# A change to a kernel

A Trainium2 kernel in raw Bass. Each change is traced through the code before it is run; then its result is given, and at the end why.

## The inputs

From the reference program:

~~~python
kernel_name = 'mk_seq_postln_d1_jaxref_r8_30e129'
~~~

The reference program's inputs, by name, type and shape:

~~~text
L0_attn_x: float32 [16, 512, 128]
L0_attn_w_qkv: float32 [128, 384]
L0_attn_b_qkv: float32 [384]
L0_attn_w_proj: float32 [128, 128]
L0_attn_b_proj: float32 [128]
L0_ffn_attn_nw: float32 [128]
L0_ffn_attn_nb: float32 [128]
L0_ffn_wg: float32 [128, 8]
L0_ffn_inter_w: float32 [8, 128, 512]
L0_ffn_inter_b: float32 [8, 512]
L0_ffn_output_w: float32 [8, 512, 128]
L0_ffn_output_b: float32 [8, 128]
L0_ffn_res_inter_w: float32 [128, 512]
L0_ffn_res_inter_b: float32 [512]
L0_ffn_res_output_w: float32 [512, 128]
L0_ffn_res_output_b: float32 [128]
L0_ffn_res_coef: float32 [128, 2]
~~~

## The kernel

This version passes the check below. Parts that the changes do not touch are left out, as marked.

~~~python
from contextlib import ExitStack
import concourse.bass as bass
from concourse import mybir
F32 = mybir.dt.float32
F32R = mybir.dt.float32r
BF16 = mybir.dt.bfloat16
U32 = mybir.dt.uint32
ALU = mybir.AluOpType
ACT = mybir.ActivationFunctionType
AX = mybir.AxisListType
P = 128
LN_EPS = 1e-5
GATE_LN_EPS = 1e-12
def build(nc, x_tok, x_T, w_attn, b_proj, small, inter_w, output_w, res_w, res_out_w, res_out_b, consts, tokens,
          out):
    NB, T, D = x_tok.shape
    J = T // P
    E, _, I = inter_w.shape
    IC = I // P
    S = NB * T
# ... lines 21 to 29 left out
    def moments(ve, stats, mom, var, steps, done):
        ve.tensor_reduce(mom[:, :, 0:2], stats[:].rearrange("p j (h f) -> p j f h", h=2)[:, :, 1:3], AX.X, ALU.add)\
            .then_inc(steps, 1)
        ve.tensor_tensor(mom[:, :, 2], stats[:, :, 1], stats[:, :, 4], ALU.subtract).then_inc(steps, 1)
        ve.wait_ge(steps, done + 2)
        ve.scalar_tensor_tensor(var[:], mom[:, :, 2], 0.25, mom[:, :, 2], ALU.mult, ALU.mult).then_inc(steps, 1)
        ve.wait_ge(steps, done + 3)
        ve.scalar_tensor_tensor(var[:], mom[:, :, 1], 1.0 / D, var[:], ALU.mult, ALU.add).then_inc(steps, 1)
    with ExitStack() as ctx:
        def sb(name, shape, dt=F32):
            return ctx.enter_context(nc.sbuf_tensor(name, shape, dt))
        def sem(name):
            return ctx.enter_context(nc.semaphore(name))
# ... lines 43 to 50 left out
        bproj_row = sb("bproj_row", [1, D])
# ... lines 52 to 55 left out
        ones_row = sb("ones_row", [2, P])
        bias_rows = sb("bias_rows", [P, D])
        bv_b = sb("bv_b", [P, P])
        expo = sb("expo", [P, 3 * J])
        aH = sb("aH", [P, D], F32R)
        aL = sb("aL", [P, D], F32R)
        c_z = sb("c_z", [P, 1])
        w_vp = sb("w_vp", [P, D])
        b_vp = sb("b_vp", [P, D])
# ... lines 65 to 74 left out
        psum = [ctx.enter_context(nc.psum_tensor(f"bank{i}", [P, 512], F32)) for i in range(8)]
# ... lines 76 to 125 left out
        def res_low(ve, b, u):
            ve.wait_ge(xH_ready, b + 1)
            wait(ve, in2_done, IC * (b - 1))
            ve.tensor_tensor(xL[:, u], kept_T[:, b], xH[:, u].bitcast(F32), ALU.subtract).then_inc(xL_ready, 1)
# ... lines 130 to 137 left out
        def res_gelu(act, b, u, c):
            act.wait_ge(in2_done, IC * b + c + 1)
            wait(act, out2_done, b - 1)
            act.activation(h2[:, u, c], psum[c][:], ACT.Gelu_apprx_tanh, bias=res_bias[:, c:c + 1])\
                .then_inc(h2_ready, 1)
        def res_down(pe, b, u, k, j):
# ... lines 144 to 146 left out
            for c in range(IC):
                if j == 0:
                    pe.wait_ge(h2_ready, IC * b + c + 1)
                mm = pe.matmul(R, h2[:, u, c, j * P:(j + 1) * P], res_out[:, c], start=False,
                               stop=(c == IC - 1), skip_group_check=True)
# ... lines 152 to 155 left out
        def near_down(pe, b, u, j):
            pe.wait_ge(bias_set, b + j + 1)
            for c in range(IC):
                if j == 0:
                    pe.wait_ge(h2_ready, IC * b + c + 1)
                mm = pe.matmul(near_bank(j), h2[:, u, c, j * P:(j + 1) * P], res_out[:, c], start=False,
                               stop=(c == IC - 1), skip_group_check=True)
            mm.then_inc(near_done, 1)
        def last_down(pe, b, u, j):
# ... lines 165 to 168 left out
            for c in range(IC):
                mm = pe.matmul(R, h2[:, u, c, j * P:(j + 1) * P], res_out[:, c], start=False,
                               stop=(c == IC - 1), skip_group_check=True)
# ... lines 172 to 206 left out
        def scatter(po, b, u, blocks):
            po.wait_ge(slot_ready, b + 1)
            for j in blocks:
# ... lines 210 to 213 left out
        def attention():
# ... lines 215 to 235 left out
            loc = sb("loc", [P, 2, J])
            slo = sb("slo", [P, 2, J])
            qk_loaded = sem("qk_loaded")
            vp_loaded = sem("vp_loaded")
            vecs_loaded = sem("vecs_loaded")
            table_set = sem("table_set")
            table_in = sb("table_in", [P, 1])
            emptied = sem("emptied")
            empty_set = sem("empty_set")
            tok_loaded = sem("tok_loaded")
            tok_set = sem("tok_set")
            zero_set = sem("zero_set")
            prep = sem("prep")
            prep_g = sem("prep_g")
            prep_mm = sem("prep_mm")
            prep_w = sem("prep_w")
            consts_loaded = sem("consts_loaded")
            res_w_loaded = sem("res_w_loaded")
            xt_loaded = [sem(f"xt_loaded{i}") for i in range(2)]
            x_loaded = [sem(f"x_loaded{i}") for i in range(2)]
            xtH_ready = sem("xtH_ready")
            xtL_ready = sem("xtL_ready")
            xb_ready = sem("xb_ready")
# ... lines 259 to 264 stand in the diff
            t_done = sem("t_done")
            pv_done = sem("pv_done")
            oT_ready = sem("oT_ready")
            proj_done = sem("proj_done")
            rinv_ready = sem("rinv_ready")
            stats_ready = sem("stats_ready")
            mom_step = sem("mom_step")
            vq_ready = sem("vq_ready")
            rs_ready = sem("rs_ready")
            nb_ready = sem("nb_ready")
            xn_ready = sem("xn_ready")
            xnT_done = sem("xnT_done")
            xnT_ready = sem("xnT_ready")
            logit_done = sem("logit_done")
            gate_step = sem("gate_step")
            mask_ready = sem("mask_ready")
            gex_ready = sem("gex_ready")
            rank_done = sem("rank_done")
            slot_step = sem("slot_step")
            coef_step = sem("coef_step")
            scale_ready = sem("scale_ready")
            GS = 8
            SS = 4
            CS = 6
            V_DMAS = 2
            def real(b):
                return not isinstance(b, int) or 0 <= b < NB
            def schedule(eng, step):
                for i in range(NB):
                    step(i, i % 2)
# ... lines 295 to 300 stand in the diff
                    wait(sp, pv_done, b - 1)
                    sp.dma_start(x_in[:, u].rearrange("p j d -> p (j d)"),
                                 x_tok.rearrange("b (p j) d -> p b (j d)", j=J)[:, bass.ds(b, 1)])\
                        .then_inc(x_loaded[u], 16)
                sp.dma_start(w_raw[:, 0:2].rearrange("p n d -> p (n d)"), w_attn[:, 0:2 * D]).then_inc(qk_loaded, 16)
                load_xt(0, 0)
                load_xt(1, 1)
                sp.dma_start(w_raw[:, 2:4].rearrange("p n d -> p (n d)"), w_attn[:, 2 * D:4 * D])\
                    .then_inc(vp_loaded, 16)
                load_x(0, 0)
                sp.dma_start(tok_t[:], tokens).then_inc(tok_loaded, 16)
                sp.dma_start(res_raw[:], res_w).then_inc(res_w_loaded, 16)
                sp.dma_start(res_out[:], res_out_w.rearrange("(c p) d -> p c d", p=P)).then_inc(res_loaded, 16)
                sp.dma_start(bias_rows[:], res_out_b[0:1].broadcast_to([P, D])).then_inc(bias_loaded, 16)
                load_xt(2, 0)
                slots_z = slots_dram.rearrange("(q p m r) d -> q p m (r d)", q=4, p=P, r=J)
                moe_z = moe_dram.rearrange("(q p m r) d -> q p m (r d)", q=4, p=P, r=J)
                def step(i, u):
                    v = 1 - u
                    if real(i + 3):
                        load_xt(i + 3, v)
                    if real(i + 1):
                        load_x(i + 1, v)
                    if i < 2:
                        sp.wait_ge(empty_set, 3)
                        for q in (2 * i, 2 * i + 1):
                            sp.dma_start(slots_z[q], empty_t[:].rearrange("p (a j) d -> p a (j d)", a=1)
                                         .broadcast_to([P, S // (4 * P * J), J * RW])).then_inc(emptied, 16)
                    if 4 <= i < 8:
                        sp.dma_start(moe_z[i - 4], zero_t[:].rearrange("p (a n) -> p a n", a=1)
                                     .broadcast_to([P, S // (4 * P * J), J * D])).then_inc(moe_zeroed, 16)
                schedule(sp, step)
                load_weights(sp, 0, 0)
                load_weights(sp, 1, 1)
                for k in range(2):
                    sp.wait_ge(scattered[k], 16 * J * NB // 2)
                load_tile(sp, 0, 0)
                load_tile(sp, 1, 1)
            def tensor(pe):
                def keep_busy(n):
                    for _ in range(n):
                        pe.matmul(psum[7][:, 0:P], ones_b[:], ones_b[:], start=True, stop=True)
                pe.wait_ge(prep, 1)
                keep_busy(22)
                pe.wait_ge(qk_loaded, 16)
                pe.matmul(psum[0][:, 0:D], w_raw[:, 0], w_raw[:, 1], start=True, stop=True).then_inc(prep_mm, 1)
                pe.wait_ge(vecs_loaded, 16 * V_DMAS)
# ... lines 348 to 356 stand in the diff
                        pe.matmul(psum[j][:], zL[:, u, q], xtH[:, u], start=False, stop=False)
                        pe.matmul(psum[j][:], zH[:, u, q], xtL[:, u], start=False, stop=True)\
                            .then_inc(scores_done, 1)
                def values(b, u, blocks):
                    if blocks[0] == 0:
                        pe.wait_ge(x_loaded[u], (b // 2 + 1) * 16)
                        pe.wait_ge(probT_ready, J * (b + 1))
                        wait(pe, r1_ready, J * b)
                    for k in blocks:
                        mm = pe.matmul(psum[6][:], x_in[:, u, k], probT[:, u, k], start=(k == 0), stop=(k == J - 1))
                    if blocks[-1] == J - 1:
                        mm.then_inc(pv_done, 1)
                def rank(b, u):
                    pe.wait_ge(mask_ready, b + 1)
                    pe.wait_ge(gate_step, GS * b + 7)
                    R = psum[7][:, 0:J * E].rearrange("p (j e) -> p j e", j=J)
                    pe.matmul(R, upper_b[:], msum[:, u:u + 1].broadcast_to([P, J, E]),
                              start=True, stop=False, skip_group_check=True)
                    pe.matmul(R, ones_b[:], tsum[:, u:u + 1].broadcast_to([P, J, E]),
                              start=False, stop=False, skip_group_check=True)
                    for k in range(J - 1):
                        mm = pe.matmul(R[:, k + 1:J], ident_b[:],
                                       maskb[:, u, k:k + 1, :].broadcast_to([P, J - 1 - k, E]),
                                       start=False, stop=(k == J - 2), skip_group_check=True)
                    mm.then_inc(rank_done, 1)
                def project(b, u):
                    pe.wait_ge(xtL_ready, b + 1)
                    wait(pe, prob_ready, J * (b - 1) + 1)
                    pe.matmul(psum[0][:], aH[:], xtH[:, u], start=True, stop=False)
                    pe.matmul(psum[0][:], aL[:], xtH[:, u], start=False, stop=False)
                    pe.matmul(psum[0][:], aH[:], xtL[:, u], start=False, stop=True).then_inc(z_done, 1)
                def turn_xn(b, u):
                    pe.wait_ge(xn_ready, J * (b + 1))
                    wait(pe, slot_step, SS * (b - 1) + 1)
                    for j in range(J):
                        mm = pe.transpose(psum[7][:, j * P:(j + 1) * P], rows[:, b, j, 0:D], ident)
                    mm.then_inc(xnT_done, 1)
                def turn_probs(b, u, blocks):
                    for j in blocks:
                        pe.wait_ge(prob_ready, J * b + j + 1)
                        wait(pe, probT_ready, J * b + j - 1)
                        for k in range(J):
                            mm = pe.matmul(psum[4 + j % 2][:, k * P:(k + 1) * P],
                                           prob[:, j, k * P:(k + 1) * P], ident, is_transpose=True,
                                           start=(k == 0), stop=(k == J - 1), skip_group_check=True)
                        mm.then_inc(t_done, 1)
                def out_proj(b, u):
                    pe.wait_ge(oT_ready, b + 1)
                    for j in range(J):
                        mm = pe.matmul(psum[6][:, j * D:(j + 1) * D], oT[:, j * P:(j + 1) * P], w_vp[:],
                                       start=(j == 0), stop=(j == J - 1), skip_group_check=True)
                    mm.then_inc(proj_done, 1)
                def logits(b, u):
                    pe.wait_ge(xnT_ready, b + 1)
                    for j in range(J):
# ... lines 412 to 434 stand in the diff
                        scores(i, u, range(J))
                    if real(i - 1):
                        values(i - 1, v, range(J))
                    if i > 0 and real(i + 1):
                        project(i + 1, v)
                    if i == 3:
                        pe.wait_ge(prep, 10)
                    if real(i - 3):
                        rank(i - 3, v)
                    if real(i):
                        turn_probs(i, u, (0,))
                    if real(i - 2):
                        turn_xn(i - 2, u)
                    if real(i - 1):
                        out_proj(i - 1, v)
                    if real(i):
                        turn_probs(i, u, (1,))
                    if real(i - 2):
# ... lines 453 to 467 stand in the diff
                rank(NB - 3, 1)
                values(NB - 1, 1, (1, 2, 3))
                turn_xn(NB - 2, 0)
                out_proj(NB - 1, 1)
                logits(NB - 2, 0)
                pe.wait_ge(prob_ready, J * NB)
                for c in range(IC):
                    res_up(pe, 0, 0, c)
                rank(NB - 2, 0)
                res_up(pe, 1, 1, 0)
                res_up(pe, 1, 1, 1)
                turn_xn(NB - 1, 1)
                res_up(pe, 1, 1, 2)
                logits(NB - 1, 1)
                res_up(pe, 1, 1, 3)
                pe.wait_ge(res_loaded, 16)
                pe.wait_ge(prep_w, 3)
                pe.wait_ge(probT_ready, J * NB)
                res_down(pe, 0, 0, 0, 0)
                rank(NB - 1, 1)
                for j in range(1, J):
                    res_down(pe, 0, 0, 0, j)
                for c in range(IC):
                    res_up(pe, 2, 0, c)
                    res_down(pe, 1, 1, 1, c)
                res_down(pe, 2, 0, 2, 0)
            def scalar(act):
                act.dma_start(vecs[:], small).then_inc(vecs_loaded, 16)
                act.dma_start(bproj_row[:], b_proj.rearrange("(a d) -> a d", a=1)).then_inc(vecs_loaded, 16)
                act.wait_ge(prep, 1)
                act.activation(table_in[:], ones_b[:, 0:1], ACT.Copy).then_inc(table_set, 1)
                def x_high(b, u):
                    act.wait_ge(xt_loaded[u], (b // 2 + 1) * 16)
                    wait(act, scores_done, J * (b - 1))
                    act.activation(xtH[:, u], xt_in[:, u], ACT.Copy).then_inc(xtH_ready, 1)
                def z_high(b, u):
                    act.wait_ge(z_done, b + 1)
# ... lines 505 to 512 stand in the diff
                            wait(act, rinv_ready, b - 1)
                        act.activation(prob[:, j], psum[j][:], ACT.Exp, bias=nmax[:, u, j:j + 1],
                                       accum_out=rsum[:, u, j:j + 1]).then_inc(prob_ready, 1)
                def normalise(b, u):
                    act.wait_ge(nb_ready, b + 1)
                    for j in range(J):
                        act.activation(rows[:, b, j, 0:D], r1[:, u, j], ACT.Identity, bias=nb[:, u, j:j + 1],
                                       scale=rs[:, u, 0, j:j + 1]).then_inc(xn_ready, 1)
                def gate_exp(b, u):
                    act.wait_ge(gate_step, GS * b + 4)
                    wait(act, coef_step, CS * (b - 1))
                    act.activation(gex[:, u], lgd[:, u], ACT.Exp).then_inc(gex_ready, 1)
                def o_copy(b, u):
                    act.wait_ge(pv_done, b + 1)
                    wait(act, proj_done, b)
                    act.activation(oT[:], psum[6][:], ACT.Copy).then_inc(oT_ready, 1)
                def xnT_copy(b, u):
                    act.wait_ge(xnT_done, b + 1)
                    act.activation(kept_T[:, b], psum[7][:], ACT.Identity, bias=ln_b, scale=ln_w).then_inc(xnT_ready, 1)
                def probT_copy(b, u, j):
                    act.wait_ge(t_done, J * b + j + 1)
                    wait(act, pv_done, b - 1)
                    act.activation(probT[:, u, :, j * P:(j + 1) * P],
                                   psum[4 + j % 2][:].rearrange("p (k q) -> p k q", k=J), ACT.Copy)\
# ... lines 537 to 547 stand in the diff
                probT_copy(0, 0, 2)
                probT_copy(0, 0, 3)
# ... lines 550 to 556 stand in the diff
                        normalise(i - 2, u)
                    if real(i - 1):
                        o_copy(i - 1, v)
                    if real(i + 2):
                        x_high(i + 2, u)
                    if real(i + 1):
                        z_high(i + 1, v)
                    if real(i - 2):
                        xnT_copy(i - 2, u)
                    if real(i):
                        for j in range(J):
                            probT_copy(i, u, j)
                    if i >= NB - 2:
                        res_high(act, i - (NB - 2), i - (NB - 2))
                for i in range(1, NB):
                    step(i, i % 2)
                normalise(NB - 2, 0)
                gate_exp(NB - 3, 1)
                act.wait_ge(bias_loaded, 16)
                bias_in(act, 0, 0)
                bias_in(act, 1, 1)
                o_copy(NB - 1, 1)
                xnT_copy(NB - 2, 0)
                for c in range(IC):
                    res_gelu(act, 0, 0, c)
                normalise(NB - 1, 1)
                xnT_copy(NB - 1, 1)
                res_high(act, 2, 0)
                bias_in(act, 2, 2)
                for c in range(IC):
                    res_gelu(act, 1, 1, c)
                gate_exp(NB - 2, 0)
                gate_exp(NB - 1, 1)
                res_keep(act, 0)
                for c in range(IC):
                    res_gelu(act, 2, 0, c)
                res_keep(act, 1)
            def vector(ve):
                ve.memset(ones_b[:], 1.0).then_inc(prep, 1)
                ve.memset(ones_row[:], 1.0).then_inc(prep, 1)
# ... lines 597 to 613 stand in the diff
                    ve.scalar_tensor_tensor(zL[:, u], psum[7 if b == 1 else 0][:], c_z[:], zH[:, u].bitcast(F32),
                                            ALU.add, ALU.subtract).then_inc(zL_ready, 1)
                def row_max(b, u, j):
                    ve.wait_ge(scores_done, J * b + j + 1)
                    wait(ve, prob_ready, J * (b - 2) + j + 1)
                    ve.tensor_reduce(nmax[:, u, j:j + 1], psum[j][:], AX.X, ALU.max, negate=True)\
                        .then_inc(max_ready, 1)
                def norm_bias(b, u):
                    ve.wait_ge(rs_ready, b + 1)
                    wait(ve, xn_ready, J * (b - 1))
                    ve.scalar_tensor_tensor(nb[:, u], mom[:, :, 0], -0.5, rs[:, u, 0], ALU.mult, ALU.mult)\
                        .then_inc(nb_ready, 1)
                def gate_sums(b, u):
                    ve.wait_ge(gex_ready, b + 1)
                    wait(ve, coef_step, CS * b)
                    ve.tensor_reduce(gsum[:, 0], gex[:, u, :, 0:E], AX.X, ALU.add).then_inc(coef_step, 1)
                    ve.tensor_reduce(gsum[:, 1], gex[:, u, :, E:NG], AX.X, ALU.add).then_inc(coef_step, 1)
                    ve.wait_ge(coef_step, CS * b + 2)
                    ve.reciprocal(grec[:], gsum[:]).then_inc(coef_step, 1)
                def rank_pick(b, u):
                    R = psum[7][:, 0:J * E].rearrange("p (j e) -> p j e", j=J)
                    ve.wait_ge(rank_done, b + 1)
                    wait(ve, slot_step, SS * b)
                    ve.tensor_tensor(lsel[:], R, maskb[:, u], ALU.mult).then_inc(slot_step, 1)
                    ve.wait_ge(slot_step, SS * b + 1)
                    wait(ve, coef_step, CS * (b - 1))
                    ve.tensor_reduce(loc[:, u], lsel[:], AX.X, ALU.add).then_inc(slot_step, 1)
                def slot_base(b, u):
                    ve.wait_ge(slot_step, SS * b + 2)
                    ve.scalar_tensor_tensor(slo[:, 0], cm[:, u], -float(CAP), loc[:, u], ALU.mult, ALU.add)\
                        .then_inc(slot_step, 1)
                def slot_kept(b, u):
                    ve.wait_ge(slot_step, SS * b + 3)
                    ve.scalar_tensor_tensor(slo[:, 1], loc[:, u], float(CAP), slo[:, 0], ALU.is_lt, ALU.mult)\
                        .then_inc(slot_step, 1)
                def slot_number(b, u):
                    ve.wait_ge(slot_step, SS * b + 4)
                    ve.tensor_scalar(slot_all[:, b], slo[:, 1], float(S), None, ALU.add).then_inc(slot_ready, 1)
                def gate_coefs(b, u):
                    ve.wait_ge(coef_step, CS * b + 3)
                    ve.tensor_tensor(coef_all[:, bass.ds(b, 1), :, 0:2], gex[:, u, :, E:NG], spread(grec[:, 1], 2),
                                     ALU.mult).then_inc(coef_step, 1)
                def gate_share(b, u):
                    ve.wait_ge(coef_step, CS * b + 4)
                    ve.tensor_tensor(cg[:, u], coefs(b, 1), grec[:, 0], ALU.mult).then_inc(coef_step, 1)
                def slot_coef(b, u):
                    ve.wait_ge(coef_step, CS * b + 5)
                    ve.scalar_tensor_tensor(coefs(b, 2), loc[:, u], float(CAP), cg[:, u], ALU.is_lt, ALU.mult)\
# ... lines 662 to 683 left out
                def x_norm(b, u):
# ... lines 685 to 688 left out
                    for j in range(J):
                        ve.scalar_tensor_tensor(r1[:, u, j], psum[6][:, j * D:(j + 1) * D], rinv[:, j:j + 1],
                                                xb[:, u, j], ALU.mult, ALU.add).then_inc(r1_ready, 1)
# ... lines 692 to 700 left out
                    ve.tensor_scalar(vq[:, u, 0:2],
                                     var[:].rearrange("p (a j) -> p a j", a=1).broadcast_to([P, 2, J]),
                                     1.0 + GATE_LN_EPS, GATE_LN_EPS * LN_EPS, ALU.mult, ALU.add)\
                        .then_inc(vq_ready, 1)
                    ve.tensor_scalar(vq[:, u, 2], var[:], 0.25, 0.25 * LN_EPS, ALU.mult, ALU.add)\
# ... lines 706 to 710 left out
                def gate(b, u):
# ... lines 712 to 718 left out
                    ve.tensor_reduce(gmx[:, 1], L[:, :, E:NG], AX.X, ALU.max).then_inc(gate_step, 1)
                    after(1)
                    wait(ve, gex_ready, b - 1)
                    ve.tensor_tensor(lgd[:, u, :, 0:E], L[:, :, 0:E], spread(gmx[:, 0], E), ALU.subtract)\
                        .then_inc(gate_step, 1)
                    after(2)
                    ve.tensor_tensor(lgd[:, u, :, E:NG], L[:, :, E:NG], spread(gmx[:, 1], 2), ALU.subtract)\
                        .then_inc(gate_step, 1)
                    after(3)
                    ve.scalar_tensor_tensor(cand[:], lgd[:, u, :, 0:E], 0.0, desc, ALU.is_ge, ALU.mult)\
                        .then_inc(gate_step, 1)
                    after(5)
                    wait(ve, slot_step, SS * (b - 1))
                    ve.tensor_reduce(cm[:, u], cand[:], AX.X, ALU.max).then_inc(gate_step, 1)
                    after(6)
                    wait(ve, rank_done, b - 1)
                    ve.tensor_tensor(maskb[:, u], desc, spread(cm[:, u], E), ALU.is_equal)\
                        .then_inc(mask_ready, 1)
                    ve.wait_ge(mask_ready, b + 1)
                    with nc.allow_low_precision(reason="a sum of four zeros and ones is exact"):
                        ve.tensor_reduce(msum[:, u], maskb[:, u].rearrange("p j e -> p e j"), AX.X, ALU.add)\
                            .then_inc(gate_step, 1)
# ... lines 741 to 751 stand in the diff
                    ve.tensor_copy(upper_b[:], cst[:, P:2 * P]).then_inc(prep, 1)
                    ve.memset(tsum[:, 0], 0.0).then_inc(prep_w, 1)
                    ve.wait_ge(prep_w, 1)
                    ve.wait_ge(res_w_loaded, 16)
                    ve.tensor_copy(resH[:], res_raw[:]).then_inc(prep_w, 1)
                    ve.wait_ge(prep_w, 2)
                    ve.tensor_tensor(resL[:], res_raw[:], resH[:].bitcast(F32), ALU.subtract).then_inc(prep_w, 1)
                def step(i, u):
                    v = 1 - u
# ... lines 761 to 766 stand in the diff
                        gate(i - 3, v)
                    if real(i - 1):
                        row_sums(i - 1, v)
                    if real(i - 3):
                        gate_sums(i - 3, v)
                        slots_and_coefs(i - 3, v)
                    if i == 1:
                        split_weights()
                    if i > 0 and real(i + 1):
                        z_low(i + 1, v)
                    if real(i - 3):
                        slot_coef(i - 3, v)
                    if i == NB - 1:
                        res_low(ve, 0, 0)
                    if real(i - 1):
                        x_norm(i - 1, v)
                schedule(ve, step)
                gate(NB - 3, 1)
                row_sums(NB - 1, 1)
                norm_bias(NB - 2, 0)
                slots(NB - 3, 1)
                res_low(ve, 1, 1)
                coefs_after(NB - 3, 1)
# ... lines 790 to 800 left out
            def gpsimd(po):
# ... lines 802 to 805 left out
                po.memset(expo[:, 0:J], -0.5).then_inc(prep_g, 1)
                po.memset(expo[:, J:2 * J], 0.5).then_inc(prep_g, 1)
                po.memset(expo[:, 2 * J:3 * J], -0.5).then_inc(prep_g, 1)
                po.wait_ge(vecs_loaded, 16 * V_DMAS)
                po.tensor_copy(bv_b[:], b_v.broadcast_to([P, P])).then_inc(prep_g, 1)
                po.wait_ge(prep_g, 4)
                def x_low(b, u):
                    po.wait_ge(xtH_ready, b + 1)
                    wait(po, scores_done, J * (b - 1))
                    po.tensor_tensor(xtL[:, u], xt_in[:, u], xtH[:, u].bitcast(F32), ALU.subtract)\
                        .then_inc(xtL_ready, 1)
                def x_bias(b, u):
                    po.wait_ge(x_loaded[u], (b // 2 + 1) * 16)
                    wait(po, r1_ready, J * (b - 1))
                    po.tensor_tensor(xb[:, u], x_in[:, u],
                                     b_vp[:].rearrange("p (a d) -> p a d", a=1).broadcast_to([P, J, D]),
                                     ALU.add).then_inc(xb_ready, 1)
                def power(b, u):
                    po.wait_ge(vq_ready, 2 * b + 2)
                    wait(po, xn_ready, J * (b - 1))
                    po.tensor_tensor(rs[:, u, 0], vq[:, u, 0], expo[:, 0:J], ALU.pow).then_inc(rs_ready, 1)
                def scale(b, u):
                    wait(po, s_ready, b - 1)
                    po.tensor_tensor(rs[:, u, 1:3], vq[:, u, 1:3],
                                     expo[:, J:3 * J].rearrange("p (a j) -> p a j", a=2), ALU.pow)\
                        .then_inc(scale_ready, 1)
# ... lines 832 to 838 stand in the diff
                    .then_inc(tok_set, 1)
                po.wait_ge(prep, 8)
                def step(i, u):
                    v = 1 - u
                    if real(i - 2):
                        power(i - 2, u)
                        scale(i - 2, u)
                    if real(i):
                        x_bias(i, u)
                    if real(i + 2):
                        x_low(i + 2, u)
                    if real(i - 3):
                        if isinstance(i, int) and i == 3:
                            po.wait_ge(emptied, 64)
                            po.wait_ge(tok_set, 1)
                        scatter(po, i - 3, v, range(J if i < NB - 1 else J - 1))
                schedule(po, step)
                power(NB - 2, 0)
                scatter(po, NB - 4, 0, (J - 1,))
                scatter(po, NB - 3, 1, range(J))
                power(NB - 1, 1)
                scatter(po, NB - 2, 0, range(J))
                scatter(po, NB - 1, 1, range(J))
                scale(NB - 2, 0)
                scale(NB - 1, 1)
                po.wait_ge(s_ready, NB)
            return sync, tensor, scalar, vector, gpsimd
        def experts():
# ... lines 867 to 889 left out
            def tensor(pe):
                def turn(t, k):
                    pe.wait_ge(s_loaded[k % 2], (t // 2 + 1) * 16)
                    wait(pe, sT_ready, t)
                    for j in range(J):
                        mm = pe.matmul(psum[7][:, j * P:(j + 1) * P], s_in[:, t % RING, j, 0:D], ident,
                                       is_transpose=True, start=(j == 0), stop=(j == J - 1), skip_group_check=True)
# ... lines 897 to 917 left out
                def back(t):
                    pe.wait_ge(eT_ready, t + 1)
                    wait(pe, e_ready, t)
                    for j in range(J):
                        mm = pe.matmul(psum[5][:, j * P:(j + 1) * P], eT[:, j * P:(j + 1) * P], ident,
                                       is_transpose=True, start=(j == 0), stop=(j == J - 1), skip_group_check=True)
# ... lines 924 to 942 left out
            def scalar(act):
                def s_norm(t, u):
                    act.wait_ge(sT_done, t + 1)
                    wait(act, sL_ready, t)
                    act.activation(s_f[:], psum[7][:], ACT.Identity, bias=ln_b, scale=ln_w).then_inc(sT_ready, 1)
                def gelu(t, e, k, c):
                    act.wait_ge(in_done, IC * t + c + 1)
                    wait(act, hL_ready, IC * (t - 1) + c + 1)
                    act.activation(h[:, c], psum[c][:], ACT.Gelu_apprx_tanh,
                                   bias=e_bcol[:, e, c:c + 1]).then_inc(h_ready, 1)
                def e_bias(t):
                    act.wait_ge(down_done, IC * (t + 1))
                    wait(act, back_done, t)
                    act.activation(eT[:], psum[4][:], ACT.Identity, bias=e_obcol[:, t // TPE:t // TPE + 1]).then_inc(eT_ready, 1)
# ... lines 957 to 969 left out
                def weigh_kept(b, j):
                    act.activation(rows[:, b, j, 0:D], rows[:, b, j, 0:D], ACT.Copy, scale=coef_all[:, b, j, 3:4])\
# ... lines 972 to 1024 left out
            def vector(ve):
                def prepare(e, w):
                    ve.wait_ge(wiH_ready, e + 1)
                    wait(ve, in_done, IC * TPE * (e - 1))
                    ve.tensor_tensor(wiL[:, w], wi_in[:, w], wiH[:, w].bitcast(F32), ALU.subtract)\
                        .then_inc(wiL_ready, 1)
                def prepare_out(e, w):
                    ve.wait_ge(woH_ready, e + 1)
                    wait(ve, down_done, IC * TPE * (e - 1))
                    ve.tensor_tensor(woL[:, w], wo_in[:, w], woH[:, w].bitcast(F32), ALU.subtract)\
                        .then_inc(woL_ready, 1)
                def s_split(t, u):
# ... lines 1037 to 1040 left out
                    ve.tensor_tensor(sL[:, u], s_f[:], sH[:, u].bitcast(F32), ALU.subtract).then_inc(sL_ready, 1)
                def h_split(t, u, c):
# ... lines 1043 to 1046 left out
                    ve.tensor_tensor(hL[:, u, c], h[:, c], hH[:, u, c].bitcast(F32), ALU.subtract)\
# ... lines 1048 to 1065 left out
        def residual():
# ... lines 1067 to 1125 left out
            def scalar(act):
                def weigh(b, u):
                    wait(act, y1_ready, J * (b - 1))
                    for j in range(J):
                        act.activation(y0[:, u, j], rows[:, b, j, 0:D], ACT.Copy, scale=coef_all[:, b, j, 3:4])\
                            .then_inc(y0_ready, 1)
                def weigh_near():
                    b = NB - 2
                    act.wait_ge(y1_ready, J * (b - 1))
                    for j in range(J):
                        act.activation(y0[:, b % 2, j], rows[:, b, j, 0:D], ACT.Copy, scale=coef_all[:, b, j, 3:4])\
# ... lines 1137 to 1166 left out
                for j in range(J - 1):
                    act.activation(res[:, u, j], y1[:, (NB - 2) % 4, j], ACT.Identity, bias=nb_e[:, j:j + 1],
                                   scale=rs_e[:, j:j + 1]).then_inc(near_normed, 1)
# ... lines 1170 to 1173 left out
            def gpsimd(po):
# ... lines 1175 to 1178 left out
                def norm(b, u):
# ... lines 1180 to 1182 left out
                    for j in range(J):
                        po.tensor_scalar(res[:, u, j], y2[:, u, j], mean2[:, u, j:j + 1], rs2[:, u, j:j + 1],
                                         ALU.subtract, ALU.mult).then_inc(res_ready, 1)
# ... lines 1186 to 1195 left out
                po.tensor_tensor(nb_e[:], neg_e[:, 0:J], rs_e[:, 0:J], ALU.mult).then_inc(nb_e_ready, 1)
                po.wait_ge(ve_e_ready, 2)
                po.tensor_tensor(rs_e[:, SPLIT:], ve_e[:, SPLIT:], expo_e[:, SPLIT:], ALU.pow).then_inc(rs_e_ready, 1)
            def vector(ve):
                def first(b, k):
# ... lines 1201 to 1208 left out
                    for j in range(J):
                        kept = rows[:, b, j, 0:D] if b < EARLY else y0[:, b % 2, j]
                        ve.scalar_tensor_tensor(y1[:, k, j], r[:, j * D:(j + 1) * D], coef_all[:, b, j, 0:1],
                                                kept, ALU.mult, ALU.add).then_inc(y1_ready, 1)
                def second(b, u, k):
                    ve.wait_ge(moe_loaded[k], (b // 4 + 1) * 16)
                    wait(ve, res_ready, J * (b - 1))
                    for j in range(J):
                        ve.wait_ge(y1_ready, J * b + j + 1)
                        ve.scalar_tensor_tensor(y2[:, u, j], moe[:, k, j], coef_all[:, b, j, 2:3], y1[:, k, j],
                                                ALU.mult, ALU.add).then_inc(y2_ready, 1)
                    end(b, u)
                def moe_first(b, u, k):
# ... lines 1222 to 1227 left out
                    for j in range(J):
                        ve.scalar_tensor_tensor(y1[:, k, j], moe[:, k, j], coef_all[:, b, j, 2:3], y0[:, u, j],
                                                ALU.mult, ALU.add).then_inc(moe_added, 1)
                def end_block(b, j):
# ... lines 1232 to 1239 left out
                    ve.scalar_tensor_tensor(y1[:, b % 4, j], r, coef_all[:, b, j, 0:1], y1[:, b % 4, j],
                                            ALU.mult, ALU.add).then_inc(y_e_ready, 1)
                    ve.wait_ge(y_e_ready, n + 1)
                    ve.bn_stats(st_e[:, n], y1[:, b % 4, j]).then_inc(st_e_ready, 1)
                def end_spread(g, first_n, last_n):
# ... lines 1245 to 1247 left out
                    ve.tensor_scalar(neg_e[:, n], mom_e[:, n, 0], -0.5, None, ALU.mult).then_inc(neg_e_ready, 1)
                    ve.wait_ge(mom2_step, MS * (NB - 2 + g) + MS)
                    ve.tensor_scalar(ve_e[:, n], var_e[:, n], LN_EPS, None, ALU.add).then_inc(ve_e_ready, 1)
                def end_norm(b, j, normed):
# ... lines 1252 to 1257 left out
                    ve.tensor_scalar(res[:, u, j], y1[:, b % 4, j], neg_e[:, n:n + 1], rs_e[:, n:n + 1],
                                     ALU.add, ALU.mult).then_inc(normed, 1)
# ... lines 1260 to 1265 left out
                def spread_of(b, u):
                    ve.wait_ge(st2_ready, J * (b + 1))
                    moments(ve, st2, mom2, var2, mom2_step, MS * b)
                    ve.tensor_scalar(mean2[:, u], mom2[:, :, 0], 0.5, None, ALU.mult).then_inc(mean2_ready, 1)
                    ve.wait_ge(mom2_step, MS * b + MS)
                    wait(ve, rs2_ready, b - 1)
                    ve.tensor_scalar(ve2[:, u], var2[:], LN_EPS, None, ALU.add).then_inc(ve2_ready, 1)
# ... lines 1273 to 1330 left out
        with ExitStack() as place:
            xtH = place.enter_context(nc.sbuf_tensor("xtH", [P, 2, T], F32R))
            xtL = place.enter_context(nc.sbuf_tensor("xtL", [P, 2, T], F32R))
            zH = place.enter_context(nc.sbuf_tensor("zH", [P, 2, T], F32R))
            zL = place.enter_context(nc.sbuf_tensor("zL", [P, 2, T], F32R))
            xt_in = place.enter_context(nc.sbuf_tensor("xt_in", [P, 2, T], F32))
            w_raw = place.enter_context(nc.sbuf_tensor("w_raw", [P, 4, D], F32))
# ... lines 1338 to 1346 left out
            a_f = place.enter_context(nc.sbuf_tensor("a_f", [P, D], F32))
# ... lines 1348 to 1392 left out
def kernel(**inputs):
# ... lines 1394 to 1398 left out
    NB, T, D = x.shape
    P_, J = 128, T // 128
    E, _, I = a["ffn_inter_w"].shape
# ... lines 1402 to 1430 left out
~~~

## The check

Each version is built for the chip and then run in the instruction-level simulator with its race detector on. The run must end, and the outputs must be finite and agree with the reference within bounds. A version can fail by a data race, a semaphore race, a deadlock, NaN or inf, wrong values, a read of memory that it has not written, or a refusal by the build. The simulator fills memory that was never written with NaN and refuses most reads of bytes that still belong to an earlier tile.

## Change 1, to the kernel above

~~~diff
--- before.py
+++ after.py
@@ -259,6 +259,8 @@
             z_done = sem("z_done")
             zH_ready = sem("zH_ready")
             zL_ready = sem("zL_ready")
+            z0_high = sem("z0_high")
+            z0_low = sem("z0_low")
             scores_done = sem("scores_done")
             max_ready = sem("max_ready")
             prob_ready = sem("prob_ready")
@@ -295,6 +297,8 @@
             def sync(sp):
                 def load_xt(b, u):
                     wait(sp, xtL_ready, b - 1)
+                    if b == 2:
+                        sp.wait_ge(z_done, 1)
                     sp.dma_start(xt_in[:, u], x_T[:, bass.ds(b * T, T)]).then_inc(xt_loaded[u], 16)
                 def load_x(b, u):
                     wait(sp, xb_ready, b - 1)
@@ -348,9 +352,9 @@
                 pe.matmul(psum[1][:, 0:1], w_raw[:, 1], b_q, start=True, stop=True).then_inc(prep_mm, 1)
                 keep_busy(6)
                 def scores(b, u, blocks):
-                    if blocks[0] == 0:
-                        pe.wait_ge(zL_ready, b + 1)
                     for j in blocks:
+                        if j == (0 if b else 1):
+                            pe.wait_ge(zL_ready, b + 1)
                         wait(pe, prob_ready, J * (b - 1) + j + 1)
                         q = slice(j * P, (j + 1) * P)
                         pe.matmul(psum[j][:], zH[:, u, q], xtH[:, u], start=True, stop=False)
@@ -412,23 +416,12 @@
                         mm = pe.matmul(psum[7][:, j * NG:(j + 1) * NG], kept_T[:, b, j * P:(j + 1) * P], gc_w[:],
                                        start=True, stop=True)
                     mm.then_inc(logit_done, 1)
-                pe.wait_ge(prep, 4)
-                pe.wait_ge(xtH_ready, 1)
-                pe.matmul(psum[0][:], aH[:], xtH[:, 0], start=True, stop=False)
-                pe.wait_ge(prep, 5)
-                pe.matmul(psum[0][:], aL[:], xtH[:, 0], start=False, stop=False)
+                pe.wait_ge(prep, 3)
+                pe.wait_ge(xt_loaded[0], 16)
+                pe.matmul(psum[0][:], a_f[:], xt_in[:, 0], start=True, stop=True).then_inc(z_done, 1)
+                keep_busy(6)
                 pe.wait_ge(xtL_ready, 1)
-                pe.matmul(psum[0][:], aH[:], xtL[:, 0], start=False, stop=True).then_inc(z_done, 1)
-                pe.wait_ge(vp_loaded, 16)
-                pe.matmul(psum[4][:, 0:D], w_raw[:, 2], w_raw[:, 3], start=True, stop=True).then_inc(prep_mm, 1)
-                pe.wait_ge(xtL_ready, 2)
-                pe.matmul(psum[7][:], aH[:], xtH[:, 1], start=True, stop=False)
-                pe.matmul(psum[7][:], aL[:], xtH[:, 1], start=False, stop=False)
-                pe.matmul(psum[7][:], aH[:], xtL[:, 1], start=False, stop=True).then_inc(z_done, 1)
-                pe.wait_ge(prep, 2)
-                pe.wait_ge(prep_g, 4)
-                pe.matmul(psum[5][:, 0:D], bv_b[:], w_raw[:, 3], start=True, stop=False)
-                pe.matmul(psum[5][:, 0:D], ones_row[0:1, :], bproj_row[:], start=False, stop=True).then_inc(prep_mm, 1)
+                pe.wait_ge(z0_low, 1)
                 def step(i, u):
                     v = 1 - u
                     if i > 1:
@@ -453,15 +446,27 @@
                         logits(i - 2, u)
                     if real(i):
                         turn_probs(i, u, (2, 3))
-                scores(0, 0, range(J))
-                pe.wait_ge(prep, 8)
+                scores(0, 0, (0, 1, 2))
+                pe.wait_ge(prep, 6)
+                pe.wait_ge(xtL_ready, 2)
+                pe.matmul(psum[7][:], aH[:], xtH[:, 1], start=True, stop=False)
+                pe.matmul(psum[7][:], aL[:], xtH[:, 1], start=False, stop=False)
+                pe.matmul(psum[7][:], aH[:], xtL[:, 1], start=False, stop=True).then_inc(z_done, 1)
+                scores(0, 0, (3,))
                 pe.wait_ge(consts_loaded, 16)
                 turn_probs(0, 0, (0, 1))
+                pe.wait_ge(vp_loaded, 16)
+                pe.wait_ge(prep_g, 4)
+                pe.matmul(psum[6][:, 0:D], w_raw[:, 2], w_raw[:, 3], start=True, stop=True, skip_group_check=True)
+                pe.matmul(psum[6][:, D:2 * D], bv_b[:], w_raw[:, 3], start=True, stop=False, skip_group_check=True)
+                pe.matmul(psum[6][:, D:2 * D], ones_row[0:1, :], bproj_row[:], start=False, stop=True,
+                          skip_group_check=True).then_inc(prep_mm, 1)
                 scores(1, 1, (0, 1))
                 turn_probs(0, 0, (2,))
                 scores(1, 1, (2,))
                 turn_probs(0, 0, (3,))
                 scores(1, 1, (3,))
+                pe.wait_ge(prep, 8)
                 for i in range(1, NB):
                     step(i, i % 2)
                 values(NB - 1, 1, (0,))
@@ -505,8 +510,8 @@
                     wait(act, scores_done, J * (b - 1))
                     act.activation(zH[:, u], psum[7 if b == 1 else 0][:], ACT.Identity, bias=c_z[:])\
                         .then_inc(zH_ready, 1)
-                def exps(b, u):
-                    for j in range(J):
+                def exps(b, u, blocks):
+                    for j in blocks:
                         act.wait_ge(max_ready, J * b + j + 1)
                         wait(act, t_done, J * (b - 1) + j + 1)
                         if j == 0:
@@ -537,11 +542,14 @@
                         .then_inc(probT_ready, 1)
                 x_high(0, 0)
                 act.dma_start(cst[:], consts).then_inc(consts_loaded, 16)
+                act.wait_ge(prep, 4)
+                act.wait_ge(z_done, 1)
+                act.activation(zH[:, 0, 0:P], psum[0][:, 0:P], ACT.Identity, bias=c_z[:]).then_inc(z0_high, 1)
+                act.activation(zH[:, 0, P:], psum[0][:, P:], ACT.Identity, bias=c_z[:]).then_inc(zH_ready, 1)
                 x_high(1, 1)
-                act.wait_ge(prep, 6)
-                z_high(0, 0)
+                exps(0, 0, (0, 1))
                 z_high(1, 1)
-                exps(0, 0)
+                exps(0, 0, (2, 3))
                 probT_copy(0, 0, 0)
                 probT_copy(0, 0, 1)
                 x_high(2, 0)
@@ -550,7 +558,7 @@
                 def step(i, u):
                     v = 1 - u
                     if real(i):
-                        exps(i, u)
+                        exps(i, u, range(J))
                     if real(i - 3):
                         gate_exp(i - 3, v)
                     if real(i - 2):
@@ -597,17 +605,20 @@
                 ve.wait_ge(prep_mm, 1)
                 scale = float(D) ** -0.5
                 ve.tensor_scalar(a_f[:], psum[0][:, 0:D], scale, None, ALU.mult).then_inc(prep, 1)
-                ve.wait_ge(prep, 3)
-                ve.tensor_copy(aH[:], a_f[:]).then_inc(prep, 1)
-                ve.wait_ge(prep, 4)
-                ve.tensor_tensor(aL[:], a_f[:], aH[:].bitcast(F32), ALU.subtract).then_inc(prep, 1)
+                ve.wait_ge(prep_mm, 2)
+                ve.tensor_scalar(c_z[:], psum[1][:, 0:1], scale, None, ALU.mult).then_inc(prep, 1)
                 ve.wait_ge(xtH_ready, 1)
                 ve.tensor_tensor(xtL[:, 0], xt_in[:, 0], xtH[:, 0].bitcast(F32), ALU.subtract).then_inc(xtL_ready, 1)
-                ve.wait_ge(prep_mm, 2)
-                ve.tensor_scalar(c_z[:], psum[1][:, 0:1], scale, None, ALU.mult).then_inc(prep, 1)
-                ve.wait_ge(xtH_ready, 2)
-                ve.tensor_tensor(xtL[:, 1], xt_in[:, 1], xtH[:, 1].bitcast(F32), ALU.subtract).then_inc(xtL_ready, 1)
-                ve.wait_ge(prep, 6)
+                ve.wait_ge(prep, 4)
+                ve.tensor_copy(aH[:], a_f[:]).then_inc(prep, 1)
+                ve.wait_ge(prep, 5)
+                ve.tensor_tensor(aL[:], a_f[:], aH[:].bitcast(F32), ALU.subtract).then_inc(prep, 1)
+                ve.wait_ge(z0_high, 1)
+                ve.scalar_tensor_tensor(zL[:, 0, 0:P], psum[0][:, 0:P], c_z[:], zH[:, 0, 0:P].bitcast(F32),
+                                        ALU.add, ALU.subtract).then_inc(z0_low, 1)
+                ve.wait_ge(zH_ready, 1)
+                ve.scalar_tensor_tensor(zL[:, 0, P:], psum[0][:, P:], c_z[:], zH[:, 0, P:].bitcast(F32),
+                                        ALU.add, ALU.subtract).then_inc(zL_ready, 1)
                 def z_low(b, u):
                     ve.wait_ge(zH_ready, b + 1)
                     wait(ve, scores_done, J * (b - 1))
@@ -741,11 +752,6 @@
                     after(7)
                     wait(ve, rank_done, b)
                     ve.tensor_tensor(tsum[:, 1 - u], tsum[:, u], msum[:, u], ALU.add).then_inc(gate_step, 1)
-                z_low(0, 0)
-                ve.wait_ge(prep_mm, 4)
-                ve.tensor_copy(w_vp[:], psum[4][:, 0:D]).then_inc(prep, 1)
-                ve.tensor_copy(b_vp[:], psum[5][:, 0:D]).then_inc(prep, 1)
-                z_low(1, 1)
                 def split_weights():
                     ve.wait_ge(consts_loaded, 16)
                     ve.tensor_copy(ident_b[:], ident).then_inc(prep, 1)
@@ -761,6 +767,11 @@
                     if real(i):
                         for j in range(J):
                             row_max(i, u, j)
+                    if i == 0:
+                        z_low(1, 1)
+                        ve.wait_ge(prep_mm, 3)
+                        ve.tensor_copy(w_vp[:], psum[6][:, 0:D]).then_inc(prep, 1)
+                        ve.tensor_copy(b_vp[:], psum[6][:, D:2 * D]).then_inc(prep, 1)
                     if real(i - 2):
                         norm_bias(i - 2, u)
                     if real(i - 3):
@@ -832,7 +843,8 @@
                     po.wait_ge(scale_ready, b + 1)
                     po.tensor_tensor(coef_all[:, bass.ds(b, 1), :, 3], rs[:, u, 1], rs[:, u, 2], ALU.mult)\
                         .then_inc(s_ready, 1)
-                po.wait_ge(xtL_ready, 2)
+                po.wait_ge(xtL_ready, 1)
+                x_low(1, 1)
                 po.wait_ge(tok_loaded, 16)
                 po.tensor_copy(rows[:].rearrange("p b j d -> p (b j) d")[:, :, D:RW].bitcast(U32),
                                tok_t[:].rearrange("p (n a) -> p n a", a=1).broadcast_to([P, NB * J, RW - D]))\
~~~

### Trace

1. Hunks in order.
- Semaphores: adds `z0_high`, `z0_low`.
- `load_xt`: for b == 2 adds `sp.wait_ge(z_done, 1)` before refilling `xt_in[:, 0]`.
- `scores`: for b == 0 the `zL_ready` wait moves from j = 0 to j = 1; banks 0..3.
- PE prologue: z of batch 0 becomes one fp32 matmul `a_f` x `xt_in[:, 0]` into `psum[0]`; `keep_busy(6)` on `psum[7]`; waits on `xtL_ready` 1 and `z0_low` 1.
- PE middle: `scores(0, 0, (0, 1, 2))`, z of batch 1 into `psum[7]`, score block 3, w_vp/b_vp products moved to `psum[6]`, `prep_mm` ends at 3.
- ACT: `exps` takes blocks; `zH[:, 0]` is written in two parts, signalling `z0_high` and `zH_ready`.
- DVE: `c_z` is prep 4, `aH` 5, `aL` 6; `zL[:, 0]` in two parts, signalling `z0_low` and `zL_ready`; w_vp, b_vp copies move into step 0.
- GpSimd: `x_low(1, 1)` takes over `xtL[:, 1]`.

2. Prep counts. ones_b = 1, ones_row = 2, a_f = 3, c_z = 4, aH = 5, aL = 6, w_vp = 7, b_vp = 8, then ident_b and upper_b reach 10. PE waits 3 before reading `a_f`, 6 before `aH`/`aL`; ACT waits 4 before `c_z`. The DVE reads `a_f` for `aH` after `ve.wait_ge(prep, 4)` and `aH` after 5. These agree, and the later waits for 8 and 10 keep their meaning.

3. `load_xt(2, 0)`. Readers of `xt_in[:, 0]` are ACT (xtH), DVE (xtL) and now PE. The DVE's subtract follows `xtH_ready` 1 and gives `xtL_ready` 1, which the refill waits for; PE's read is closed by the added `sp.wait_ge(z_done, 1)`. For batch 3, slot 1 is refilled after `xtL_ready` 2, given by GpSimd's `x_low(1, 1)`, itself after `xtH_ready` 2.

4. Can two engines' increments of `xtL_ready` be confused? The DVE gives the first; GpSimd executes `po.wait_ge(xtL_ready, 1)` before producing the second. The order is fixed, and PE's wait for 1 can be met only by the DVE.

5. PE z of batch 0: `pe.wait_ge(prep, 3)` and `pe.wait_ge(xt_loaded[0], 16)` cover both operands. `psum[0]` held the `a_f` product, already read by the DVE when prep is 3. Output is 512 fp32, one bank, both operands fp32 in SBUF, so it is legal. `z_done` becomes 1.

6. The split z, slot 0. ACT, after prep 4 and `z_done` 1:
`act.activation(zH[:, 0, 0:P], psum[0][:, 0:P], ...).then_inc(z0_high, 1)`
`act.activation(zH[:, 0, P:], psum[0][:, P:], ...).then_inc(zH_ready, 1)`
DVE, after `z0_high` 1, reads `psum[0][:, 0:P]` and gives `z0_low` 1; then it waits `zH_ready` 1 and reads `psum[0][:, P:]`, giving `zL_ready` 1. Columns 128..511 of bank 0 are thus still owed two reads when `z0_low` reaches 1, the DVE's certainly.

7. Who may write bank 0 next? PE runs `pe.wait_ge(z0_low, 1)` and then `scores(0, 0, (0, 1, 2))`. At j = 0 the test `if j == (0 if b else 1)` compares 0 with 1, so there is no `zL_ready` wait. `wait(pe, prob_ready, J * (b - 1) + j + 1)` has the argument -3, which nothing useful can hold back. Then comes `pe.matmul(psum[j][:], zH[:, u, q], xtH[:, u], start=True, stop=False)` with j = 0: all 512 columns of `psum[0]`.
Does anything order this after the DVE's read of `psum[0][:, P:]`? That read follows `z0_low` on the DVE's own queue and signals only `zL_ready`, which PE first waits for at j = 1, after the three matmuls of block 0. No edge exists. The operands themselves (`zH`/`zL` columns 0:P) are ready; it is the destination bank that is still live. ACT's read of `psum[0][:, P:]` is likewise not behind any wait of PE: `z0_low` implies only `z0_high`, issued before that activation completes.

8. Size of the window: PE needs only `z0_low`, while the DVE starts its second instruction after that same completion and streams 384 columns out of PSUM. The write lands inside this read. Besides the overwritten data, the Trainium skill's PSUM page says a TensorE write together with a ScalarE or VectorE access in one bank and quadrant is a collision error, whatever the columns.

9. A smaller instance of the same page's rule: after `z0_high`, ACT reads `psum[0][:, P:]` while the DVE reads `psum[0][:, 0:P]`. Different columns, same bank, all four quadrants; that page counts read against read as a collision too. Whether the detector flags two reads is open, but step 7 does not depend on it.

10. Remaining places, deadlock first. ACT does `x_high(1, 1)` before `exps(0, 0, (0, 1))`, so GpSimd gives `xtL_ready` 2, PE computes z of batch 1 and block 3, and `scores_done` reaches 4. The DVE's four `row_max` calls complete; ACT's `z_high(1, 1)` has `z_done` 2; `z_low(1, 1)` follows with `zH_ready` 2. PE's `turn_probs(0, 0, (0, 1))` needs `prob_ready` 2, given before `z_high(1, 1)`. `prep_mm` 3 follows without dependence on the DVE's later work. No cycle.

11. Banks 6 and 7. `psum[6]` receives the two products in columns 0:D and D:2D, each with its own start; the second start clears bits, but the first product is finished, and its data stays. The `ones_row` matmul accumulates only on columns D:2D, where bits were just set. The DVE reads them after `prep_mm` 3, and PE waits for prep 8 before `values(0, ...)`. `psum[7]` gets z of batch 1 after `keep_busy(6)` on the same engine; its readers finish before `zL_ready` 2, and `scores(1, 1, ...)` waits for that before later users of bank 7.

12. Weighing. The certain fault is PE's block 0 score matmul writing all of `psum[0]` with ACT's and the DVE's reads of columns P: unordered against it; it comes in the prologue, before any output exists. The same overlap could also spoil values, yet the detector would meet the race first. The forecast is a data race on bank 0.

Verdict before the run: it fails with a data race (chance of passing: 3 in 100).

### Result

The version failed with a data race.

~~~text
PsumBankConflict: PSUM bank conflict (core 0): DVE READ(bank0) and the earlier Activation READ(bank0) both use PSUM bank 0, partitions 0-31, and nothing orders them: the earlier instruction is Activation instruction #7 and engine DVE is only synchronized with Activation instructions through #6.
Prior Instruction I-2926 : ACT Activation out=[dt.float32r@zH_set+128:[[1024, 128], [1, 384]]] in=[dt.float32@bank0_set+128:[[512, 128], [1, 384]], dt.float32@c_z_set:[[1, 128], [1, 1]], 1, 0] func=ActivationFunctionType.Identity  update:S[zH_ready]++1
Current Instruction I-4345 : DVE TensorScalarPtr wait:S[z0_high]>=1 out=[dt.float32r@zL_set:[[1024, 128], [1, 128]]] in=[dt.float32@bank0_set:[[512, 128], [1, 128]], dt.float32@c_z_set:[[1, 128], [1, 1]], dt.float32@zH_set:[[1024, 128], [1, 128]]] op0=AluOpType.add reverse0=False op1=AluOpType.subtract reverse1=False apply_transpose=False is_tensor_scalar_addr=False is_scalar_tensor_tensor=True is_tensor_tensor_scan=False negate_second_output=False  update:S[z0_low]++1
~~~

## Trying a fix

Step 9 found this pair: I-4345, released by `z0_high`, reads bank 0 beside ACT's I-2926, covered only by `zH_ready`. Step 7's unordered score write shares the cause. Columns P: need another bank; bank 4 stays free until `turn_probs`, which follows `zL_ready` 1.

~~~diff
--- before.py
+++ after.py
@@ -419,5 +419,6 @@
                 pe.wait_ge(prep, 3)
                 pe.wait_ge(xt_loaded[0], 16)
-                pe.matmul(psum[0][:], a_f[:], xt_in[:, 0], start=True, stop=True).then_inc(z_done, 1)
+                pe.matmul(psum[0][:, 0:P], a_f[:], xt_in[:, 0, 0:P], start=True, stop=True)
+                pe.matmul(psum[4][:, P:], a_f[:], xt_in[:, 0, P:], start=True, stop=True).then_inc(z_done, 1)
                 keep_busy(6)
                 pe.wait_ge(xtL_ready, 1)
@@ -546,5 +547,5 @@
                 act.wait_ge(z_done, 1)
                 act.activation(zH[:, 0, 0:P], psum[0][:, 0:P], ACT.Identity, bias=c_z[:]).then_inc(z0_high, 1)
-                act.activation(zH[:, 0, P:], psum[0][:, P:], ACT.Identity, bias=c_z[:]).then_inc(zH_ready, 1)
+                act.activation(zH[:, 0, P:], psum[4][:, P:], ACT.Identity, bias=c_z[:]).then_inc(zH_ready, 1)
                 x_high(1, 1)
                 exps(0, 0, (0, 1))
@@ -618,5 +619,5 @@
                                         ALU.add, ALU.subtract).then_inc(z0_low, 1)
                 ve.wait_ge(zH_ready, 1)
-                ve.scalar_tensor_tensor(zL[:, 0, P:], psum[0][:, P:], c_z[:], zH[:, 0, P:].bitcast(F32),
+                ve.scalar_tensor_tensor(zL[:, 0, P:], psum[4][:, P:], c_z[:], zH[:, 0, P:].bitcast(F32),
                                         ALU.add, ALU.subtract).then_inc(zL_ready, 1)
                 def z_low(b, u):
~~~

Bank 0 now has one ACT read and one DVE read, chained by `z0_high` and `z0_low` before block 0 overwrites it. Bank 4's reads are chained by `zH_ready` and `zL_ready`, awaited at block 1. `z_done` still rises once, on the later matmul, so its count and the refill of `xt_in` hold. The remaining risk is a second fault in the reordered prologue, perhaps an alias in a left-out line; the printed waits show none. Chance of passing: 85 in 100.

The patched version passed the check.

The run confirms that the patched version passes the check; it was not run on a chip. The patch cures the fault: columns P: are computed and read in bank 4, so both the reported pair and step 7's missing order are gone, with no wait added. It keeps both early signals and gives up no overlap. The forecast's "one DVE read" of bank 0 holds for z of batch 0 alone; the DVE also reads that bank earlier for `a_f`. The printed lines show no other place to mend.

## Why change 1 failed

The deciding rule is the one in the Trainium skill's PSUM page: two engines must not be in one bank and quadrant at once, even when both read. That page measured a ScalarE read with a VectorE read raising the error and mostly returning wrong data, so a chip running the overlap would be harmed. Before the change one activation read the whole bank, and `z_low` waited for `zH_ready` before its own read.

The trace in hindsight. The reported cause is in step 9, which left it as a secondary point with "Whether the detector flags two reads is open"; the message settles that it does.

Step 12 is false in ranking "PE's block 0 score matmul writing all of `psum[0]`" as the race met first; the first reported pair is ACT read against DVE read. Step 8 overstates with "The write lands inside this read": the order is missing, but the overlap depends on timing.

Step 7's missing edge is real in the code, though the failing run stopped before showing it. The patched version lacks the hazard: the DVE's only read of z of batch 0 in bank 0 now gives `z0_low`, and the rest lies in bank 4.

To carry over. When one whole-bank PSUM read is split into column parts with separate semaphores so that a second engine can start early, check every pair of engines by bank and quadrant, reads against reads included, since disjoint columns give no protection.
